# A change to a kernel

A Trainium2 kernel in raw Bass. Each change is traced through the code before it is run; then its result is given, and at the end why.

## The inputs

From the reference program:

~~~python
kernel_name = 'mk_adaln_ffn_d1_seqx_r8_2f0212'
~~~

The reference program's inputs, by name, type and shape:

~~~text
x: float32 [128, 32, 512]
itok_B_78_3631: int32 [128]
L0_cond_log_dt: float32 [32]
L0_cond_C: float32 [32, 64, 2]
L0_cond_log_A_real: float32 [32, 64]
L0_cond_A_imag: float32 [32, 64]
L0_cond_D: float32 [32]
L0_ffn_gate_w: float32 [1376, 512]
L0_ffn_up_w: float32 [1376, 512]
L0_ffn_down_w: float32 [512, 1376]
L0_ffn_gate_w_scale: float32 []
L0_ffn_up_w_scale: float32 []
L0_ffn_down_w_scale: float32 []
L0_ffn_gate_in_scale: float32 []
L0_ffn_up_in_scale: float32 []
L0_ffn_down_in_scale: float32 []
~~~

## The kernel

This version passes the check below. Parts that the changes do not touch are left out, as marked.

~~~python
from contextlib import ExitStack
import math
import numpy as np
import concourse.bass as bass
from concourse import mybir
F32 = mybir.dt.float32
F32R = mybir.dt.float32r
BF16 = mybir.dt.bfloat16
I32 = mybir.dt.int32
ALU = mybir.AluOpType
ACT = mybir.ActivationFunctionType
P = 128
B, C, L = 128, 32, 512
N = 64
I = 1376
HB = 4
NBLK = C // HB
TOK = HB * B
LB = L // P
CH = -(-I // P)
TAIL = I - (CH - 1) * P
PAIRS = (CH + 1) // 2
KA, KB = 16, 32
ANGLE, DECAY, SIN, SIN_HALF = 13, 14, 3, 7
M = KB + KA
JC = C // 2
FIRST = 2
LATE = JC - FIRST
LEN0, UNIT, STEPS = M + 1, M + 1 + 4, M + 1 + 4 + KA
CONSTS = STEPS + M
PADK = P - 1
ROW = 640
K_GROUPS = [slice(0, FIRST), slice(FIRST, 6), slice(6, JC)]
WARM = (1, 2, 6)
EARLY, MIDDLE = 2 * P, 5 * P
READ = 1
EMPTY = 2
UP20 = 2.0 ** 20
DOWN20 = 2.0 ** -20
FLOOR = 1.5 * 2.0 ** -6
TOP = 448.0 * 2.0 ** -20
MAGIC = 1.5 * 2.0 ** 23
LOG2E = 1.4426950408889634
LN2_HI = 0.693145751953125
LN2_LO = 0.6931471805599453 - LN2_HI
INV_2PI = 1.0 / (2 * math.pi)
TURN = 6.283185
PI2_1 = 6.28125
PI2_2 = 2 * math.pi - PI2_1
PI_IN = 3.1415925
def width(c):
    return P if c < CH - 1 else TAIL
def pair_rows(e):
    return (P, 2) if e < PAIRS - 1 else (TAIL, 1)
def adaln_ffn_kernel(nc, xT, xn, params, scales, unit, stepped, wg_d, wu_d, wd_d, out):
    kpad = nc.dram_tensor("kpad_scratch", (C, ROW), F32, kind="Internal")
    toep_d = bass.AP(kpad, 0, [[HB * ROW, NBLK], [1, P], [ROW, HB], [1, L]])
    with ExitStack() as ctx:
        def sb(name, shape, dt=F32):
            return ctx.enter_context(nc.sbuf_tensor(name, shape, dt))
        def sem(name):
            return ctx.enter_context(nc.semaphore(name))
        def bank(name):
            return ctx.enter_context(nc.psum_tensor(name, [P, 512], F32))
        gate_ps = [bank(f"gate_ps{i}") for i in range(2)]
        up_ps = [bank(f"up_ps{i}") for i in range(2)]
        down_ps = [bank(f"down_ps{i}") for i in range(2)]
        y_ps = [bank(f"y_ps{i}") for i in range(2)]
        wg = sb("wg", [P, LB, I], BF16)
        wu = sb("wu", [P, LB, I], BF16)
        wd = sb("wd", [P, CH, L], BF16)
        prm = sb("prm", [P, 6 * JC + CONSTS])
        sl = sb("sl", [P, 6 + B])
        dsk, cst = prm[:, 5 * JC:6 * JC], prm[:, 6 * JC:]
        scl, leni = sl[:, 0:6], sl[:, 6:].bitcast(I32)
        mask = sb("mask", [P, LB, B])
        fac = sb("fac", [P, 10])
        R_GATE, R_UP, S_GATE, S_UP, S_DOWN, R_DOWN, T_UP, D_GATE, D_UP = range(9)
        sm = sb("sm", [P, 40, JC])
        zrow = sb("zrow", [C, P])
        toep = [sb(f"toep{i}", [P, HB, L]) for i in range(2)]
        xt = [sb(f"xt{i}", [P, HB, L]) for i in range(2)]
        res = [sb(f"res{i}", [P, HB, L]) for i in range(2)]
        ym = [sb(f"ym{i}", [P, L]) for i in range(2)]
        yv = [sb(f"yv{i}", [P, 2, L]) for i in range(2)]
        yc = [sb(f"yc{i}", [P, 2, L]) for i in range(2)]
        yt = [sb(f"yt{i}", [P, 2, L]) for i in range(2)]
        yq = [sb(f"yq{i}", [P, 2, LB, TOK], BF16) for i in range(2)]
        sil = [sb(f"sil{i}", [P, TOK]) for i in range(2)]
        hv = [sb(f"hv{i}", [P, 2, TOK]) for i in range(2)]
        hc = [sb(f"hc{i}", [P, 2, TOK]) for i in range(2)]
        ht = [sb(f"ht{i}", [P, 2, TOK]) for i in range(2)]
        hq = [sb(f"hq{i}", [P, CH, TOK], BF16) for i in range(2)]
        def inside(tile, lo, *shape):
            flat = tile[:].rearrange("p a b -> p (a b)")
            flat = flat if flat.dtype == F32 else flat.bitcast(F32)
            flat = flat[:, lo:lo + math.prod(shape)]
            if len(shape) == 3:
                return flat.rearrange("p (j t m) -> p j t m", t=shape[1], m=shape[2])
            return flat.rearrange("p (j m) -> p j m", m=shape[1])
        turns, whole = inside(res[0], 0, JC, M), inside(res[0], JC * M, JC, M)
# ... lines 102 to 112 left out
        params_in, scales_in = sem("params_in"), sem("scales_in")
        gate_in, up_in = sem("gate_in"), sem("up_in")
        middle_in, weights_in, down_in = sem("middle_in"), sem("weights_in"), sem("down_in")
        xt_in = [sem(f"xt_in{i}") for i in range(2)]
        conv_in = [sem(f"conv_in{i}") for i in range(2)]
        copied = [sem(f"copied{i}") for i in range(2)]
        added = [sem(f"added{i}") for i in range(2)]
        xlast_in = sem("xlast_in")
        chain = sem("chain")
        zeros_set, zeros_in, k_stored = sem("zeros_set"), sem("zeros_in"), [sem(f"k_stored{i}") for i in range(len(K_GROUPS))]
        toep_first = [sem(f"toep_first{m}") for m in range(2 * HB)]
        unit_in, decay_ready, dec_ready = sem("unit_in"), sem("decay_ready"), sem("dec_ready")
        turned_ready, turned_copied, dec_arg_ready = sem("turned_ready"), sem("turned_copied"), sem("dec_arg_ready")
        angle_ready, sines_ready = sem("angle_ready"), sem("sines_ready")
        turns_ready, abs_turns_ready, wave_ready = sem("turns_ready"), sem("abs_turns_ready"), sem("wave_ready")
        g_ready, masks_ready, fac_ready = sem("g_ready"), sem("masks_ready"), sem("fac_ready")
        gain_chain, norm_ready, gain_ready = sem("gain_chain"), sem("norm_ready"), sem("gain_ready")
        k_ready, k_copied = sem("k_ready"), sem("k_copied")
        k_first = sem("k_first")
        gate_ready, up_ready, silu_done = sem("gate_ready"), sem("up_ready"), sem("silu_done")
        prod_done, abs_ready = sem("prod_done"), sem("abs_ready")
        t_done, hr_done, hq_ready = sem("t_done"), sem("hr_done"), sem("hq_ready")
        y_ready, ym_done, yscaled = sem("y_ready"), sem("ym_done"), sem("yscaled")
        yc_first, y_first, ym_first, yv_first = sem("yc_first"), sem("y_first"), sem("ym_first"), sem("yv_first")
        yt_done, yr_done, yq_ready = sem("yt_done"), sem("yr_done"), sem("yq_ready")
        down_ready, out_done, last_done = sem("down_ready"), sem("out_done"), sem("last_done")
        stored = sem("stored")
        def at_least(eng, s, v):
            if not (isinstance(v, int) and v <= 0):
                eng.wait_ge(s, v)
        def k_in_bank(i, half):
            js = K_GROUPS[i]
            bank, lo = (down_ps, gate_ps, down_ps)[i][half], (0, 0, 2 * KB)[i]
            return bank[0:KA, lo:lo + (js.stop - js.start) * KB].rearrange("p (j b) -> p j b", b=KB)
        def rows_of_k(i, half):
            return krow[:].rearrange("p (j f) b -> p j f b", f=2)[:, K_GROUPS[i], half]
        def late_half(part):
            return slice(FIRST + part * LATE // 2, FIRST + (part + 1) * LATE // 2)
        def arg_in_bank(part):
            return gate_ps[part][:, 0:LATE // 2 * M].rearrange("p (j m) -> p j m", m=M)
        def first_bank(half):
            return up_ps[0] if half else y_ps[0]
        def last_bank(t, cols):
            return gate_ps[0] if cols.start else (y_ps[0], y_ps[1], down_ps[0], down_ps[1])[t]
        block = ctx.enter_context(nc.Block())
        @block.sync
        def _(sp):
            sp.dma_start(prm[:], params).then_inc(params_in, 16)
            sp.dma_start(sl[:], scales).then_inc(scales_in, 16)
            sp.wait_ge(zeros_set, 1)
            sp.dma_start(bass.AP(kpad, 0, [[ROW, C], [1, PADK]]), zrow[:, 0:PADK]).then_inc(zeros_in, 16)
            sp.dma_start(unit_tile[:, 0], unit).then_inc(unit_in, 16)
            sp.dma_start(by_step, stepped).then_inc(unit_in, 16)
            def load_x_t(g, par):
                sp.dma_start(xt[par][:], xT[g]).then_inc(xt_in[par], 16)
            def load_toep(g, par):
                sp.dma_start(toep[par][:], toep_d[g]).then_inc(conv_in[par], 16)
            def copy_x(g, par):
                sp.dma_start(out[:, bass.ts(g, HB), :], xn[:, bass.ts(g, HB), :]).then_inc(copied[par], 16)
            load_x_t(0, 0)
            load_x_t(1, 1)
            def store_k(b):
                lo, n = 2 * K_GROUPS[b].start, 2 * (K_GROUPS[b].stop - K_GROUPS[b].start)
                if b:
                    sp.wait_ge(k_copied, 2 * b)
                else:
                    sp.wait_ge(k_first, 2)
                sp.dma_start(bass.AP(kpad, lo * ROW + PADK, [[KB, KA], [ROW, n], [1, KB]]),
                             krow[:, lo:lo + n, :]).then_inc(k_stored[b], 16)
# ... lines 182 to 191 left out
            def next_conv(g, par):
                at_least(sp, y_ready, HB * (g - 1))
                load_x_t(g, par)
                load_toep(g, par)
# ... lines 196 to 211 left out
            for t, part, cols in LAST_PARTS:
                sp.wait_ge(last_done, t + part + 1)
                sp.dma_start(out[:, HB * (NBLK - 1) + t, cols], xt[0][:, t, cols]).then_inc(stored, 16)
            sp.wait_ge(stored, 16 * len(LAST_PARTS))
        @block.gpsimd
        def _(pool):
            nc.gpsimd.memset(zrow[:], 0.0).then_inc(zeros_set, 1)
            pool.wait_ge(zeros_in, 16)
            pool.wait_ge(scales_in, 16)
            pool.dma_start(wg[:, :, 0:EARLY], wg_d[:, :, 0:EARLY]).then_inc(gate_in, 16)
            pool.dma_start(wu[:, :, 0:EARLY], wu_d[:, :, 0:EARLY]).then_inc(up_in, 16)
            def s(i, n=1):
                return sm[:, i:i + n, :]
            pool.wait_ge(decay_ready, 1)
            nc.gpsimd.tensor_tensor(s(31, 2), s(37, 2), s(9).broadcast_to([P, 2, JC]), ALU.mult)
            nc.gpsimd.tensor_tensor(s(27), s(9), s(9), ALU.mult).then_inc(gain_chain, 1)
            pool.wait_ge(gain_chain, 1)
            nc.gpsimd.tensor_tensor(s(27), s(27), s(28), ALU.add).then_inc(norm_ready, 1)
            nc.gpsimd.tensor_tensor(s(33), s(30), s(31), ALU.subtract)
            nc.gpsimd.tensor_tensor(s(34), s(29), s(32), ALU.add).then_inc(gain_ready, 1)
            for k in range(LB):
                masked = nc.gpsimd.tensor_scalar(mask[:, k, :], leni, cst[:, LEN0 + k:LEN0 + k + 1], None, ALU.is_gt)
            masked.then_inc(masks_ready, 1)
            pool.wait_ge(toep_first[HB - 1], 16)
            pool.dma_start(wg[:, :, EARLY:MIDDLE], wg_d[:, :, EARLY:MIDDLE]).then_inc(middle_in, 16)
            pool.dma_start(wu[:, :, EARLY:MIDDLE], wu_d[:, :, EARLY:MIDDLE]).then_inc(middle_in, 16)
            pool.dma_start(wg[:, :, MIDDLE:], wg_d[:, :, MIDDLE:]).then_inc(weights_in, 16)
            pool.dma_start(wu[:, :, MIDDLE:], wu_d[:, :, MIDDLE:]).then_inc(weights_in, 16)
            pool.wait_ge(toep_first[2 * HB - 1], 16)
            pool.dma_start(wd[:, 0:CH - 1, :],
                           wd_d[0:(CH - 1) * P, :].rearrange("(k p) n -> p k n", p=P)).then_inc(down_in, 16)
            pool.dma_start(wd[0:TAIL, CH - 1, :], wd_d[(CH - 1) * P:I, :]).then_inc(down_in, 16)
            def add_to_x(g, par, half):
                at_least(pool, out_done, EMPTY + HB * (g + 1))
                at_least(pool, copied[par], 16 * (half + 1))
                pool.dma_start(out[:, bass.ts(g, HB), :], res[par][:], accum_op=ALU.add).then_inc(added[par], 16)
            add_to_x(0, 0, 0)
            with pool.Fori(0, (NBLK - 4) // 2) as j:
# ... lines 250 to 252 left out
            add_to_x(NBLK - 2, 0, (NBLK - 2) // 2)
            pool.wait_ge(added[0], 16 * (NBLK // 2))
            pool.wait_ge(added[1], 16 * (NBLK // 2 - 1))
        @block.scalar
        def _(act):
            act.wait_ge(zeros_set, 1)
            nc.scalar.activation(sil[0][0:C, 0:1], zrow[:, 0:1], ACT.Exp)
            act.wait_ge(params_in, 16)
            act.wait_ge(decay_ready, 1)
            for j in range(FIRST):
                nc.scalar.activation(dec[:, j], cst[:, 0:M], ACT.Exp, scale=sm[:, DECAY, j:j + 1]).then_inc(dec_ready, 1)
            act.wait_ge(turned_ready, 1)
            nc.scalar.copy(decay_t[:, 0], y_ps[0][0:LATE, 0:P]).then_inc(turned_copied, 1)
            act.wait_ge(angle_ready, 1)
            nc.scalar.activation(sm[:, SIN, :], sm[:, ANGLE, :], ACT.Sin)
            nc.scalar.activation(sm[:, SIN_HALF, :], sm[:, ANGLE, :], ACT.Sin, scale=0.5).then_inc(sines_ready, 1)
            def waves(i):
                js = K_GROUPS[i]
                act.wait_ge(turns_ready, i + 1)
                nc.scalar.activation(whole[:, js], turns[:, js], ACT.Abs).then_inc(abs_turns_ready, 1)
                nc.scalar.activation(wave[:, js, 1], turns[:, js], ACT.Sin, scale=-TURN)
                act.wait_ge(abs_turns_ready, i + 1)
                nc.scalar.activation(wave[:, js, 0], whole[:, js], ACT.Sin, bias=cst[:, M:M + 1],
                                     scale=-TURN).then_inc(wave_ready, 1)
            def copy_k(i):
                for half in range(2):
                    act.wait_ge(k_ready, 2 * i + half + 1)
                    nc.scalar.copy(rows_of_k(i, half), k_in_bank(i, half)).then_inc(k_copied, 1)
            waves(0)
            for part in range(2):
                act.wait_ge(dec_arg_ready, part + 1)
                nc.scalar.activation(dec[:, late_half(part)], arg_in_bank(part), ACT.Exp).then_inc(dec_ready, 1)
            nc.scalar.activation(sil[0][0:C, 0:1], zrow[:, 0:1], ACT.Silu)
            waves(1)
            waves(2)
            copy_k(1)
            def scale_y(g, h):
                m = HB * g + h
                q = h % 2
                at_least(act, ym_done, m + 1)
                at_least(act, yt_done, m - 1)
                nc.scalar.activation(yv[q][:, 0, :], ym[q][:], ACT.Copy, scale=fac[:, D_GATE:D_GATE + 1])
                nc.scalar.activation(yv[q][:, 1, :], ym[q][:], ACT.Copy, scale=fac[:, D_UP:D_UP + 1])
            def magnitude_y(g, h):
                m = HB * g + h
                q = h % 2
                at_least(act, yr_done, m - 1)
                gate = nc.scalar.activation(yc[q][:, 0, :], ym[q][:], ACT.Abs, scale=fac[:, R_GATE:R_GATE + 1])
                if isinstance(m, int) and m == 0:
                    gate.then_inc(yc_first, 1)
                nc.scalar.activation(yc[q][:, 1, :], ym[q][:], ACT.Abs,
                                     scale=fac[:, R_UP:R_UP + 1]).then_inc(yscaled, 1)
            def abs_prod(m, e, n):
                w, k = pair_rows(e)
                at_least(act, prod_done, n)
                at_least(act, hr_done, m - 1)
                nc.scalar.activation(hc[e % 2][0:w, 0:k], hv[e % 2][0:w, 0:k], ACT.Abs, scale=UP20).then_inc(abs_ready, 1)
            def down_scaled(g, par, half, t):
                if t == 0:
                    at_least(act, copied[par], 16 * (half + 1))
                at_least(act, down_ready, READ + HB * g + t + 1)
                nc.scalar.activation(res[par][:, t, :], down_ps[t % 2][:], ACT.Copy,
                                     scale=fac[:, S_DOWN:S_DOWN + 1]).then_inc(out_done, 1)
            def slots(g, par, half, first, ahead):
                for c in range(CH):
# ... lines 318 to 321 left out
                    at_least(act, prod_done, n - 1)
                    nc.scalar.activation(sil[b][0:w, :], gate_ps[b][0:w, :], ACT.Silu,
                                         scale=fac[0:w, S_GATE:S_GATE + 1]).then_inc(silu_done, 1)
                    if c in OUT_SLOTS[:-1] and not first:
                        down_scaled(g - 1, 1 - par, half, OUT_SLOTS.index(c))
                    if c == 1 and not first:
                        abs_prod(PAIRS * g - 1, PAIRS - 1, n - 1)
                    if c and c % 2 == 0:
                        abs_prod(PAIRS * g + c // 2 - 1, c // 2 - 1, n)
                    if ahead and c in MAGNITUDE_PLAN and not (first and MAGNITUDE_PLAN[c][1] == 0):
                        magnitude_y(g + 1, MAGNITUDE_PLAN[c][1])
                    if ahead and c in SCALE_PLAN and not (first and SCALE_PLAN[c][1] == 0):
                        scale_y(g + 1, SCALE_PLAN[c][1])
                    if c == OUT_SLOTS[-1] and not first:
                        down_scaled(g - 1, 1 - par, half, HB - 1)
            act.wait_ge(fac_ready, 1)
            for h in range(HB):
                if h:
                    scale_y(0, h)
                else:
                    cols = slice(0, L // 2)
                    act.wait_ge(ym_first, 1)
                    nc.scalar.activation(yv[0][:, 0, cols], ym[0][:, cols], ACT.Copy,
                                         scale=fac[:, D_GATE:D_GATE + 1]).then_inc(yv_first, 1)
                    nc.scalar.activation(yv[0][:, 1, cols], ym[0][:, cols], ACT.Copy,
                                         scale=fac[:, D_UP:D_UP + 1]).then_inc(yv_first, 1)
                    act.wait_ge(ym_done, 1)
                magnitude_y(0, h)
            copy_k(2)
# ... lines 351 to 361 left out
        def _(pe):
            pe.wait_ge(params_in, 16)
            def unit_terms(i):
                js = K_GROUPS[i]
                for half in range(2):
                    row = slice(N * half, N * half + 1)
                    unit_row = cst[row, UNIT:UNIT + KA]
                    if i == 0:
                        nc.tensor.matmul(k_in_bank(0, half), unit_row, dsk_first[row], start=True, stop=False)
                    else:
                        nc.tensor.matmul(k_in_bank(i, half)[:, :, 0], unit_row, dsk[row, js],
                                         start=False, stop=True).then_inc(k_ready, 1)
            def k_of(i):
                js = K_GROUPS[i]
                pe.wait_ge(g_ready, i + 1)
                for j in range(js.start, js.stop):
                    for t in range(2):
# ... lines 379 to 387 left out
            def warm_small(count):
                for n in range(count):
                    nc.tensor.matmul(y_ps[n % 2][:, 0:6 * JC + CONSTS], prm[:, 0:P], prm[:], start=True, stop=True)
            def warm(count):
                for n in range(count):
                    nc.tensor.matmul(y_ps[n % 2][:], wg[:, 0, 0:P], wg[:, 0:2, 0:EARLY], start=True, stop=True)
# ... lines 394 to 409 left out
            def conv(g, par, half, h, distances):
# ... lines 411 to 422 left out
                if d == 2:
                    last.then_inc(y_ready, 1)
            def down_part(g, par, c):
                for t, k in DOWN_ORDER[HB * c:HB * (c + 1)]:
                    w = width(k)
                    if t == 0:
                        at_least(pe, hq_ready, PAIRS * g + k // 2 + 1)
                    if k == 0:
                        at_least(pe, out_done, EMPTY + HB * g + t - 1)
                    mm = nc.tensor.matmul(down_ps[t % 2][:], hq[par][0:w, k, t * P:(t + 1) * P],
                                          wd[0:w, k, :], start=(k == 0), stop=(k == CH - 1))
                    if k == CH - 1:
                        mm.then_inc(down_ready, 1)
            def by_channel(h):
                pe.wait_ge(yq_ready, h + 1)
                cols = slice(h * B, (h + 1) * B)
                for c in range(2):
                    for ps, wt, version, ready in ((gate_ps, wg, 0, gate_ready), (up_ps, wu, 1, up_ready)):
                        for k in range(LB):
                            mm = nc.tensor.matmul(ps[c][:, cols], wt[:, k, c * P:(c + 1) * P],
                                                  yq[0][:, version, k, cols], start=(k == 0), stop=(k == LB - 1))
                        if h == HB - 1:
                            mm.then_inc(ready, 1)
            def beside(g, par, half, c, down, ahead):
                for step, h, distances in CONV_PLAN.get(c, ()):
                    if step <= ahead and (down or (step, h) != (1, 1)):
                        conv(g + step, (par + step) % 2, half + (1 if step == 2 else par), h, distances)
                if down:
                    down_part(g - 1, 1 - par, c)
# ... lines 452 to 477 left out
            for half, hi in enumerate((L // 2, L)):
                lo = half * L // 2
                for d in range(hi // P):
                    out_lo = max(lo, d * P)
                    last = nc.tensor.matmul(first_bank(half)[:, out_lo:hi], toep[0][:, 0, d * P:(d + 1) * P],
                                            xt[0][:, 0, out_lo - d * P:hi - d * P], start=(d == 0),
                                            stop=(d == hi // P - 1))
                last.then_inc(y_ready if half else y_first, 1)
            for h in range(1, HB):
                conv(0, 0, 0, h, [0, 1, 3, 2])
# ... lines 488 to 497 left out
            slots(0, 0, 0, False, 2)
            pe.wait_ge(k_copied, 2 * (len(K_GROUPS) - 1))
            pe.wait_ge(down_in, 32)
            with pe.Fori(0, (NBLK - 4) // 2) as j:
# ... lines 502 to 507 left out
            for t, chunks, cols in ((0, range(6), full), (1, range(6), full), (0, range(6, 8), full), (1, range(6, 8), full),
# ... lines 509 to 511 left out
                for k in chunks:
# ... lines 513 to 519 left out
                    if k == CH - 1:
                        mm.then_inc(down_ready, 1)
        @block.vector
        def _(dve):
            v = nc.vector
            done = [0]
            def did(ins):
                done[0] += 1
                ins.then_inc(chain, 1)
                return done[0]
            def after(tag):
                dve.wait_ge(chain, tag)
            def link(ins):
                after(did(ins))
            def s(i, n=1):
                return sm[:, i:i + n, :]
            def f(i):
                return fac[:, i:i + 1]
            def sc(i):
                return scl[:, i:i + 1]
            v.memset(fac[:], 0.0).then_inc(out_done, EMPTY)
            dve.wait_ge(params_in, 16)
            pr = prm[:, 0:5 * JC].rearrange("p (f h) -> p f h", f=5)
            ai, cc = pr[:, 2:3, :], pr[:, 3:5, :]
            dt, ar, decay = s(8), s(9), s(DECAY)
            thetas, kt, r = s(15, 3), s(0, 3), s(10, 3)
            x, kx, rx, qx, two_x, rt_x = s(19), s(20), s(21), s(22), s(23), s(24)
            expm1, norm, ai2 = s(25), s(27), s(28)
            c_ai, g, c2 = s(29, 2), s(33, 2), s(37, 2)
            sr, si, g_sr, g_si = s(35), s(36), s(29, 2), s(31, 2)
            def both(ap):
                return ap.broadcast_to([P, 2, JC])
            ex, ek, er, er2, two_k = pr[:, 0:2, :], s(0, 2), s(2, 2), s(4, 2), s(6, 2)
            even, odd = s(10, 2), s(19, 2)
            e = did(v.tensor_scalar(ex, ex, -87.0, 88.0, ALU.max, ALU.min))
            v.tensor_scalar(c2, cc, 2.0, None, ALU.mult)
            after(e)
            e = did(v.tensor_scalar(ek, ex, LOG2E, MAGIC, ALU.mult, ALU.add))
            v.tensor_tensor(ai2, ai, ai, ALU.mult)
            after(e)
            e = did(v.tensor_scalar(ek, ek, MAGIC, None, ALU.subtract))
            v.tensor_tensor(c_ai, c2, both(ai), ALU.mult)
            after(e)
            e = did(v.scalar_tensor_tensor(er, ek, -LN2_HI, ex, ALU.mult, ALU.add))
            v.tensor_scalar(two_k.bitcast(I32), ek, 127.0, 2.0 ** 23, ALU.add, ALU.mult)
            after(e)
            e = did(v.scalar_tensor_tensor(er, ek, -LN2_LO, er, ALU.mult, ALU.add))
            after(e)
            e = did(v.tensor_tensor(er2, er, er, ALU.mult))
            after(e)
            v.tensor_scalar(odd, er2, 1.0 / math.factorial(7), 1.0 / math.factorial(5), ALU.mult, ALU.add)
            e = did(v.tensor_scalar(even, er2, 1.0 / math.factorial(6), 1.0 / math.factorial(4), ALU.mult, ALU.add))
            after(e)
            v.tensor_tensor(odd, odd, er2, ALU.mult)
            e = did(v.tensor_tensor(even, even, er2, ALU.mult))
            after(e)
            v.scalar_tensor_tensor(odd, odd, 1.0 / math.factorial(3), er2, ALU.add, ALU.mult)
            e = did(v.scalar_tensor_tensor(even, even, 1.0 / math.factorial(2), er2, ALU.add, ALU.mult))
            after(e)
            e = did(v.scalar_tensor_tensor(odd, odd, 1.0, er, ALU.add, ALU.mult))
            after(e)
            e = did(v.tensor_tensor(odd, odd, even, ALU.add))
            after(e)
            e = did(v.scalar_tensor_tensor(s(8, 2), odd, 1.0, two_k, ALU.add, ALU.mult))
            after(e)
            v.scalar_tensor_tensor(decay, ar, -1.0, dt, ALU.mult, ALU.mult).then_inc(decay_ready, 1)
            a = did(v.tensor_tensor(s(15, 2), both(ai), both(dt), ALU.mult))
            after(a)
            a = did(v.tensor_scalar(s(17), s(15), float(KB), None, ALU.mult))
            dve.wait_ge(decay_ready, 1)
            b = did(v.tensor_scalar(x, decay, -87.0, None, ALU.max))
            def in_steps(ap):
                return ap.rearrange("p j (t m) -> p j t m", m=KA)
            def tau_by_j(js):
                return r[:, :, js].rearrange("p t (j o) -> p j t o", o=1).broadcast_to([P, js.stop - js.start, 3, KA])
            def steps(js):
                table = cst[:, STEPS:CONSTS].rearrange("p (o t m) -> p o t m", o=1, m=KA)
                return table.broadcast_to([P, js.stop - js.start, 3, KA])
            def decayed(i):
                js = K_GROUPS[i]
                n = js.stop - js.start
                dve.wait_ge(wave_ready, i + 1)
                dve.wait_ge(dec_ready, FIRST if i == 0 else FIRST + 2)
                return did(v.tensor_tensor(wave[:, js], wave[:, js],
                                           dec[:, js].rearrange("p j (t m) -> p j t m", t=1).broadcast_to([P, n, 2, M]),
                                           ALU.mult))
# ... lines 606 to 622 left out
            v.tensor_scalar(s(ANGLE), s(10), PI_IN, -PI_IN, ALU.min, ALU.max).then_inc(angle_ready, 1)
            js = K_GROUPS[0]
            a = did(v.tensor_tensor(in_steps(turns[:, js]), tau_by_j(js), steps(js), ALU.mult))
            after(b)
            b = did(v.tensor_scalar(qx, rx, 1.0 / math.factorial(7), None, ALU.mult))
            after(a)
            a = did(v.tensor_scalar(whole[:, js], turns[:, js], MAGIC, MAGIC, ALU.add, ALU.subtract))
            after(b)
            b = did(v.scalar_tensor_tensor(qx, qx, 1.0 / math.factorial(6), rx, ALU.add, ALU.mult))
            after(a)
            v.tensor_tensor(turns[:, js], turns[:, js], whole[:, js], ALU.subtract).then_inc(turns_ready, 1)
            after(b)
            b = did(v.scalar_tensor_tensor(qx, qx, 1.0 / math.factorial(5), rx, ALU.add, ALU.mult))
            v.tensor_scalar(two_x.bitcast(I32), kx, 127.0, 2.0 ** 23, ALU.add, ALU.mult)
            after(b)
            b = did(v.scalar_tensor_tensor(qx, qx, 1.0 / math.factorial(4), rx, ALU.add, ALU.mult))
            after(b)
            b = did(v.scalar_tensor_tensor(qx, qx, 1.0 / math.factorial(3), rx, ALU.add, ALU.mult))
            v.tensor_tensor(rt_x, rx, two_x, ALU.mult)
            after(b)
            b = did(v.scalar_tensor_tensor(qx, qx, 1.0 / math.factorial(2), rx, ALU.add, ALU.mult))
            dve.wait_ge(norm_ready, 1)
            v.reciprocal(norm, norm)
            after(b)
            b = did(v.scalar_tensor_tensor(qx, qx, 1.0, rt_x, ALU.add, ALU.mult))
            after(b)
            b = did(v.scalar_tensor_tensor(expm1, two_x, -1.0, qx, ALU.add, ALU.add))
            dve.wait_ge(gain_ready, 1)
            v.tensor_tensor(g, g, both(norm), ALU.mult)
            dve.wait_ge(sines_ready, 1)
            a = did(v.scalar_tensor_tensor(sr, s(SIN_HALF), -2.0, s(SIN_HALF), ALU.mult, ALU.mult))
            after(b)
            b = did(v.scalar_tensor_tensor(si, expm1, 1.0, s(SIN), ALU.add, ALU.mult))
            after(a)
            a = did(v.scalar_tensor_tensor(sr, expm1, 1.0, sr, ALU.add, ALU.mult))
            after(b)
            b = did(v.tensor_tensor(g_si, g, both(si), ALU.mult))
            after(a)
            a = did(v.tensor_tensor(sr, sr, expm1, ALU.add))
            damped = [decayed(0)]
            after(a)
            a = did(v.tensor_tensor(g_sr, g, both(sr), ALU.mult))
            after(a)
            v.tensor_tensor(s(38), s(29), s(32), ALU.add)
            a = did(v.tensor_tensor(s(39), s(31), s(30), ALU.subtract))
            def pair_by_j(ap, js, m):
                n = js.stop - js.start
                return ap[:, :, js].rearrange("p (o t) j -> p j t o", t=1).broadcast_to([P, n, 2, m])
            def g_of(i):
                js = K_GROUPS[i]
                w = damped[i]
                after(a)
                after(w)
                v.tensor_tensor(gu[:, js], wave[:, js, :, KB:], pair_by_j(s(38), js, KA), ALU.mult)
                w = did(v.tensor_tensor(gv[:, js], wave[:, js, :, KB:], pair_by_j(s(39), js, KA), ALU.mult))
                after(w)
                v.tensor_tensor(gk[:, js, 0], gu[:, js, 0], gv[:, js, 1], ALU.add)
                v.tensor_tensor(gk[:, js, 1], gv[:, js, 0], gu[:, js, 1], ALU.subtract).then_inc(g_ready, 1)
            g_of(0)
            js = K_GROUPS[1]
            w = did(v.tensor_tensor(in_steps(turns[:, js]), tau_by_j(js), steps(js), ALU.mult))
            dve.wait_ge(scales_in, 16)
            v.reciprocal(f(R_GATE), sc(0))
            after(w)
            w = did(v.tensor_scalar(whole[:, js], turns[:, js], MAGIC, MAGIC, ALU.add, ALU.subtract))
            v.reciprocal(f(R_UP), sc(1))
            v.reciprocal(f(R_DOWN), sc(2)).then_inc(down_ready, READ)
            after(w)
            v.tensor_tensor(turns[:, js], turns[:, js], whole[:, js], ALU.subtract).then_inc(turns_ready, 1)
            v.scalar_tensor_tensor(f(S_GATE), sc(0), UP20, sc(3), ALU.mult, ALU.mult)
            v.tensor_tensor(f(T_UP), sc(1), sc(4), ALU.mult)
            for half in range(2):
                dve.wait_ge(k_ready, half + 1)
                v.tensor_copy(rows_of_k(0, half), k_in_bank(0, half)).then_inc(k_first, 1)
            js = K_GROUPS[2]
            w = did(v.tensor_tensor(in_steps(turns[:, js]), tau_by_j(js), steps(js), ALU.mult))
            v.scalar_tensor_tensor(f(S_DOWN), sc(2), UP20, sc(5), ALU.mult, ALU.mult)
            after(w)
            w = did(v.tensor_scalar(whole[:, js], turns[:, js], MAGIC, MAGIC, ALU.add, ALU.subtract))
            v.tensor_tensor(f(S_UP), f(T_UP), f(R_DOWN), ALU.mult)
            v.tensor_scalar(f(D_GATE), f(R_GATE), DOWN20, None, ALU.mult)
            after(w)
            v.tensor_tensor(turns[:, js], turns[:, js], whole[:, js], ALU.subtract).then_inc(turns_ready, 1)
            v.tensor_scalar(f(D_UP), f(R_UP), DOWN20, None, ALU.mult).then_inc(fac_ready, 1)
            for i in range(1, len(K_GROUPS)):
                damped.append(decayed(i))
                g_of(i)
            dve.wait_ge(fac_ready, 1)
            dve.wait_ge(masks_ready, 1)
            def mask_y(g, h):
                m = HB * g + h
                q = h % 2
                at_least(dve, y_ready, m + 1)
                at_least(dve, yscaled, m - 1)
                v.tensor_tensor(ym[q][:], y_ps[q][:], mask[:].rearrange("p k b -> p (k b)"),
                                ALU.mult).then_inc(ym_done, 1)
            def sum_y(g, h):
                m = HB * g + h
                q = h % 2
                at_least(dve, yscaled, m + 1)
                v.scalar_tensor_tensor(yt[q][:], yc[q][:], FLOOR, yv[q][:], ALU.max, ALU.add).then_inc(yt_done, 1)
            def yq_of(par, h):
                return yq[par][:, :, :, h * B:(h + 1) * B].rearrange("p v k b -> p (v k) b")
            def round_y(g, par, h):
                m = HB * g + h
                q = h % 2
                at_least(dve, yt_done, m + 1)
                at_least(dve, up_ready, CH * (g - 1))
                v.scalar_tensor_tensor(yq_of(par, h), yc[q][:].rearrange("p v (k b) -> p (v k) b", k=LB), FLOOR,
                                       yt[q][:].rearrange("p v (k b) -> p (v k) b", k=LB), ALU.max, ALU.subtract,
                                       reverse1=True).then_inc(yr_done, 1)
            def clip_y(g, par, h):
                at_least(dve, yr_done, HB * g + h + 1)
                v.tensor_scalar(yq_of(par, h), yq_of(par, h), TOP, -TOP, ALU.min, ALU.max).then_inc(yq_ready, 1)
            def product(n, m, par, c):
                b, w = (par + c) % 2, width(c)
                at_least(dve, silu_done, n + 1)
                at_least(dve, up_ready, n + 1)
                if c % 2 == 0:
                    at_least(dve, t_done, m - 1)
                v.scalar_tensor_tensor(hv[c // 2 % 2][0:w, c % 2], up_ps[b][0:w, :], fac[0:w, S_UP:S_UP + 1],
                                       sil[b][0:w, :], ALU.mult, ALU.mult).then_inc(prod_done, 1)
            def rounded_sum(m, e):
                w, k = pair_rows(e)
                at_least(dve, abs_ready, m + 1)
                at_least(dve, hr_done, m - 1)
                v.scalar_tensor_tensor(ht[e % 2][0:w, 0:k], hc[e % 2][0:w, 0:k], FLOOR, hv[e % 2][0:w, 0:k],
                                       ALU.max, ALU.add).then_inc(t_done, 1)
            def rounded(m, g, par, e):
                w, k = pair_rows(e)
                at_least(dve, t_done, m + 1)
                if e == 0:
                    at_least(dve, down_ready, READ + HB * (g - 1))
                v.scalar_tensor_tensor(hq[par][0:w, 2 * e:2 * e + k, :], hc[e % 2][0:w, 0:k], FLOOR,
                                       ht[e % 2][0:w, 0:k], ALU.max, ALU.subtract, reverse1=True).then_inc(hr_done, 1)
            def clip(m, par, e):
                w, k = pair_rows(e)
                at_least(dve, hr_done, m + 1)
                part = hq[par][0:w, 2 * e:2 * e + k, :]
                v.tensor_scalar(part, part, TOP, -TOP, ALU.min, ALU.max).then_inc(hq_ready, 1)
            def residual(t, ps, part, cols):
                if t == 0:
                    dve.wait_ge(xlast_in, 16)
                dve.wait_ge(down_ready, READ + HB * (NBLK - 1) + t + part + 1)
                v.scalar_tensor_tensor(xt[0][:, t, cols], ps[:, cols], f(S_DOWN), xt[0][:, t, cols],
                                       ALU.mult, ALU.add).then_inc(last_done, 1)
            def left_over(g, par, c, before):
                last = PAIRS * g - 1
                if c == 0:
                    if PAIRS - 3 not in before.values():
                        rounded(last - 2, g - 1, 1 - par, PAIRS - 3)
                    rounded(last - 1, g - 1, 1 - par, PAIRS - 2)
                if c == 1:
                    clip(last - 2, 1 - par, PAIRS - 3)
                    clip(last - 1, 1 - par, PAIRS - 2)
                    rounded_sum(last, PAIRS - 1)
                    rounded(last, g - 1, 1 - par, PAIRS - 1)
                    clip(last, 1 - par, PAIRS - 1)
# ... lines 781 to 816 left out
            def sum_half(part):
                dve.wait_ge(yv_first, part + 1)
                dve.wait_ge(yscaled if part else yc_first, 1)
                last = v.scalar_tensor_tensor(yt[0][:, part], yc[0][:, part], FLOOR, yv[0][:, part], ALU.max, ALU.add)
                if part:
                    last.then_inc(yt_done, 1)
            for half, computed in enumerate((y_first, y_ready)):
                cols = slice(half * L // 2, (half + 1) * L // 2)
# ... lines 825 to 827 left out
                if half:
                    masked.then_inc(ym_done, 1)
                    dve.wait_ge(ym_done, 1)
                    v.tensor_scalar(yv[0][:, 0, cols], ym[0][:, cols], f(D_GATE), None, ALU.mult)
                    link(v.tensor_scalar(yv[0][:, 1, cols], ym[0][:, cols], f(D_UP), None, ALU.mult))
                else:
                    masked.then_inc(ym_first, 1)
            sum_half(0)
            mask_y(0, 1)
# ... lines 837 to 851 left out
            sum_y(1, 0)
            dve.wait_ge(k_ready, 2 * len(K_GROUPS))
            slots(0, 0, 2, None, H_BEHIND)
            for stored_k in k_stored:
# ... lines 856 to 863 left out
            rounded(last - 1, NBLK - 1, 1, PAIRS - 2)
            rounded_sum(last, PAIRS - 1)
            clip(last - 1, 1, PAIRS - 2)
            rounded(last, NBLK - 1, 1, PAIRS - 1)
            clip(last, 1, PAIRS - 1)
            for t, part, cols in LAST_PARTS:
                residual(t, last_bank(t, cols), part, cols)
CONV_PLAN = {
    7: [(2, 0, [0])], 8: [(2, 0, [1, 3])], 9: [(2, 0, [2]), (2, 1, [0])], 10: [(2, 1, [1, 3])],
    0: [(1, 1, [2])], 1: [(1, 2, [0])], 2: [(1, 2, [1, 3])], 3: [(1, 2, [2]), (1, 3, [0])],
    4: [(1, 3, [1, 3])], 5: [(1, 3, [2])],
}
MASK_PLAN = {0: 1, 3: 2, 5: 3}
SCALE_PLAN = {0: (1, 0), 1: (1, 1), 4: (1, 2), 6: (1, 3)}
MAGNITUDE_PLAN = {1: (1, 0), 2: (1, 1), 5: (1, 2), 7: (1, 3)}
SUM_PLAN = {2: 0, 3: 1, 6: 2, 9: 3}
ROUND_PLAN = {4: 0, 5: 1, 7: 2, 9: 3}
H_BEHIND = {3: 0, 7: 1, 10: 2}
H_EVEN = {3: 0, 7: 1, 9: 2, 10: 3}
H_LAST = {3: 0, 5: 1, 7: 2, 9: 3}
OUT_SLOTS = [5, 7, 9, 10]
DOWN_ORDER = [(t, k) for tiles, chunks in (((0, 1), range(6)), ((0, 1), range(6, CH)), ((2, 3), range(CH)))
              for t in tiles for k in chunks]
LAST_PARTS = [(0, 0, slice(0, L)), (1, 0, slice(0, L)), (2, 0, slice(0, L)),
              (HB - 1, 0, slice(0, 3 * P)), (HB - 1, 1, slice(3 * P, L))]
def trig_constants():
    t = np.zeros((P, CONSTS), np.float32)
    t[:, 0:KB] = np.arange(KB)
    t[:, KB:M] = KB * np.arange(KA)
    t[:, M] = math.pi / 2
    t[:, LEN0:UNIT] = np.arange(P)[:, None] + P * np.arange(LB)[None, :]
    t[:, STEPS:] = np.concatenate([np.arange(KB), np.arange(KA)]) / (2 * math.pi)
    t[0, UNIT] = t[N, UNIT] = 1.0
    return t
def kernel(**inputs):
# ... lines 899 to 904 left out
    def by_channel(z):
        return z.reshape(JC, 2, N).transpose(1, 2, 0).reshape(P, JC)
# ... lines 907 to 918 left out
    def by_k(w):
        return w.T.reshape(LB, P, I).transpose(1, 0, 2)
# ... lines 921 to 926 left out
    args = [nc.dram_tensor(k, z.shape, mybir.dt.from_np(z.dtype), kind="ExternalInput").ap() for k, z in arrays.items()]
    args.append(nc.dram_tensor("out", (B, C, L), F32, kind="ExternalOutput").ap())
# ... lines 929 to 932 left out
~~~

## The check

Each version is built for the chip and then run in the instruction-level simulator with its race detector on. The run must end, and the outputs must be finite and agree with the reference within bounds. A version can fail by a data race, a semaphore race, a deadlock, NaN or inf, wrong values, a read of memory that it has not written, or a refusal by the build. The simulator fills memory that was never written with NaN and refuses most reads of bytes that still belong to an earlier tile.

## Change 1, to the kernel above

~~~diff
--- before.py
+++ after.py
@@ -31,7 +31,7 @@
 PADK = P - 1
 ROW = 640
 K_GROUPS = [slice(0, FIRST), slice(FIRST, 6), slice(6, JC)]
-WARM = (1, 2, 6)
+WARM = (1, 1, 5)
 EARLY, MIDDLE = 2 * P, 5 * P
 READ = 1
 EMPTY = 2
@@ -73,6 +73,7 @@
         sl = sb("sl", [P, 6 + B])
         dsk, cst = prm[:, 5 * JC:6 * JC], prm[:, 6 * JC:]
         scl, leni = sl[:, 0:6], sl[:, 6:].bitcast(I32)
+        lenf = sb("lenf", [P, B])
         mask = sb("mask", [P, LB, B])
         fac = sb("fac", [P, 10])
         R_GATE, R_UP, S_GATE, S_UP, S_DOWN, R_DOWN, T_UP, D_GATE, D_UP = range(9)
@@ -125,7 +126,7 @@
         turned_ready, turned_copied, dec_arg_ready = sem("turned_ready"), sem("turned_copied"), sem("dec_arg_ready")
         angle_ready, sines_ready = sem("angle_ready"), sem("sines_ready")
         turns_ready, abs_turns_ready, wave_ready = sem("turns_ready"), sem("abs_turns_ready"), sem("wave_ready")
-        g_ready, masks_ready, fac_ready = sem("g_ready"), sem("masks_ready"), sem("fac_ready")
+        g_ready, scales_ready, fac_ready = sem("g_ready"), sem("scales_ready"), sem("fac_ready")
         gain_chain, norm_ready, gain_ready = sem("gain_chain"), sem("norm_ready"), sem("gain_ready")
         k_ready, k_copied = sem("k_ready"), sem("k_copied")
         k_first = sem("k_first")
@@ -223,15 +224,13 @@
             def s(i, n=1):
                 return sm[:, i:i + n, :]
             pool.wait_ge(decay_ready, 1)
-            nc.gpsimd.tensor_tensor(s(31, 2), s(37, 2), s(9).broadcast_to([P, 2, JC]), ALU.mult)
             nc.gpsimd.tensor_tensor(s(27), s(9), s(9), ALU.mult).then_inc(gain_chain, 1)
+            nc.gpsimd.tensor_tensor(s(31, 2), s(37, 2), s(9).broadcast_to([P, 2, JC]), ALU.mult).then_inc(gain_chain, 1)
             pool.wait_ge(gain_chain, 1)
             nc.gpsimd.tensor_tensor(s(27), s(27), s(28), ALU.add).then_inc(norm_ready, 1)
-            nc.gpsimd.tensor_tensor(s(33), s(30), s(31), ALU.subtract)
+            pool.wait_ge(gain_chain, 2)
+            nc.gpsimd.tensor_tensor(s(33), s(31), s(30), ALU.subtract)
             nc.gpsimd.tensor_tensor(s(34), s(29), s(32), ALU.add).then_inc(gain_ready, 1)
-            for k in range(LB):
-                masked = nc.gpsimd.tensor_scalar(mask[:, k, :], leni, cst[:, LEN0 + k:LEN0 + k + 1], None, ALU.is_gt)
-            masked.then_inc(masks_ready, 1)
             pool.wait_ge(toep_first[HB - 1], 16)
             pool.dma_start(wg[:, :, EARLY:MIDDLE], wg_d[:, :, EARLY:MIDDLE]).then_inc(middle_in, 16)
             pool.dma_start(wu[:, :, EARLY:MIDDLE], wu_d[:, :, EARLY:MIDDLE]).then_inc(middle_in, 16)
@@ -282,7 +281,8 @@
             for part in range(2):
                 act.wait_ge(dec_arg_ready, part + 1)
                 nc.scalar.activation(dec[:, late_half(part)], arg_in_bank(part), ACT.Exp).then_inc(dec_ready, 1)
-            nc.scalar.activation(sil[0][0:C, 0:1], zrow[:, 0:1], ACT.Silu)
+            act.wait_ge(fac_ready, 1)
+            nc.scalar.activation(sil[0][:, 0:1], fac[:, 0:1], ACT.Silu)
             waves(1)
             waves(2)
             copy_k(1)
@@ -334,7 +334,7 @@
                         scale_y(g + 1, SCALE_PLAN[c][1])
                     if c == OUT_SLOTS[-1] and not first:
                         down_scaled(g - 1, 1 - par, half, HB - 1)
-            act.wait_ge(fac_ready, 1)
+            act.wait_ge(scales_ready, 1)
             for h in range(HB):
                 if h:
                     scale_y(0, h)
@@ -545,14 +545,13 @@
             thetas, kt, r = s(15, 3), s(0, 3), s(10, 3)
             x, kx, rx, qx, two_x, rt_x = s(19), s(20), s(21), s(22), s(23), s(24)
             expm1, norm, ai2 = s(25), s(27), s(28)
-            c_ai, g, c2 = s(29, 2), s(33, 2), s(37, 2)
-            sr, si, g_sr, g_si = s(35), s(36), s(29, 2), s(31, 2)
+            c_ai, c2, h = s(29, 2), s(37, 2), s(33, 2)
+            h_cos, h_sin, turned, cos1 = s(29, 2), s(31, 2), s(35, 2), s(26)
             def both(ap):
                 return ap.broadcast_to([P, 2, JC])
-            ex, ek, er, er2, two_k = pr[:, 0:2, :], s(0, 2), s(2, 2), s(4, 2), s(6, 2)
-            even, odd = s(10, 2), s(19, 2)
+            ex, ek, er, eq, two_k = pr[:, 0:2, :], s(0, 2), s(2, 2), s(4, 2), s(6, 2)
             e = did(v.tensor_scalar(ex, ex, -87.0, 88.0, ALU.max, ALU.min))
-            v.tensor_scalar(c2, cc, 2.0, None, ALU.mult)
+            v.tensor_scalar(c2, cc, -2.0, None, ALU.mult)
             after(e)
             e = did(v.tensor_scalar(ek, ex, LOG2E, MAGIC, ALU.mult, ALU.add))
             v.tensor_tensor(ai2, ai, ai, ALU.mult)
@@ -561,26 +560,35 @@
             v.tensor_tensor(c_ai, c2, both(ai), ALU.mult)
             after(e)
             e = did(v.scalar_tensor_tensor(er, ek, -LN2_HI, ex, ALU.mult, ALU.add))
+            after(e)
+            e = did(v.scalar_tensor_tensor(er, ek, -LN2_LO, er, ALU.mult, ALU.add))
             v.tensor_scalar(two_k.bitcast(I32), ek, 127.0, 2.0 ** 23, ALU.add, ALU.mult)
             after(e)
-            e = did(v.scalar_tensor_tensor(er, ek, -LN2_LO, er, ALU.mult, ALU.add))
-            after(e)
-            e = did(v.tensor_tensor(er2, er, er, ALU.mult))
-            after(e)
-            v.tensor_scalar(odd, er2, 1.0 / math.factorial(7), 1.0 / math.factorial(5), ALU.mult, ALU.add)
-            e = did(v.tensor_scalar(even, er2, 1.0 / math.factorial(6), 1.0 / math.factorial(4), ALU.mult, ALU.add))
-            after(e)
-            v.tensor_tensor(odd, odd, er2, ALU.mult)
-            e = did(v.tensor_tensor(even, even, er2, ALU.mult))
-            after(e)
-            v.scalar_tensor_tensor(odd, odd, 1.0 / math.factorial(3), er2, ALU.add, ALU.mult)
-            e = did(v.scalar_tensor_tensor(even, even, 1.0 / math.factorial(2), er2, ALU.add, ALU.mult))
-            after(e)
-            e = did(v.scalar_tensor_tensor(odd, odd, 1.0, er, ALU.add, ALU.mult))
-            after(e)
-            e = did(v.tensor_tensor(odd, odd, even, ALU.add))
-            after(e)
-            e = did(v.scalar_tensor_tensor(s(8, 2), odd, 1.0, two_k, ALU.add, ALU.mult))
+            e = did(v.tensor_scalar(eq, er, 1.0 / math.factorial(7), None, ALU.mult))
+            dve.wait_ge(scales_in, 16)
+            v.reciprocal(f(R_GATE), sc(0))
+            after(e)
+            e = did(v.scalar_tensor_tensor(eq, eq, 1.0 / math.factorial(6), er, ALU.add, ALU.mult))
+            v.reciprocal(f(R_UP), sc(1))
+            after(e)
+            e = did(v.scalar_tensor_tensor(eq, eq, 1.0 / math.factorial(5), er, ALU.add, ALU.mult))
+            v.reciprocal(f(R_DOWN), sc(2)).then_inc(down_ready, READ)
+            after(e)
+            e = did(v.scalar_tensor_tensor(eq, eq, 1.0 / math.factorial(4), er, ALU.add, ALU.mult))
+            v.scalar_tensor_tensor(f(S_GATE), sc(0), UP20, sc(3), ALU.mult, ALU.mult)
+            after(e)
+            e = did(v.scalar_tensor_tensor(eq, eq, 1.0 / math.factorial(3), er, ALU.add, ALU.mult))
+            v.tensor_tensor(f(T_UP), sc(1), sc(4), ALU.mult)
+            after(e)
+            e = did(v.scalar_tensor_tensor(eq, eq, 1.0 / math.factorial(2), er, ALU.add, ALU.mult))
+            v.scalar_tensor_tensor(f(S_DOWN), sc(2), UP20, sc(5), ALU.mult, ALU.mult)
+            after(e)
+            e = did(v.scalar_tensor_tensor(eq, eq, 1.0, er, ALU.add, ALU.mult))
+            v.tensor_tensor(f(S_UP), f(T_UP), f(R_DOWN), ALU.mult)
+            v.tensor_scalar(f(D_GATE), f(R_GATE), DOWN20, None, ALU.mult)
+            after(e)
+            e = did(v.scalar_tensor_tensor(s(8, 2), eq, 1.0, two_k, ALU.add, ALU.mult))
+            v.tensor_scalar(f(D_UP), f(R_UP), DOWN20, None, ALU.mult).then_inc(fac_ready, 1)
             after(e)
             v.scalar_tensor_tensor(decay, ar, -1.0, dt, ALU.mult, ALU.mult).then_inc(decay_ready, 1)
             a = did(v.tensor_tensor(s(15, 2), both(ai), both(dt), ALU.mult))
@@ -634,37 +642,38 @@
             after(b)
             b = did(v.scalar_tensor_tensor(qx, qx, 1.0 / math.factorial(5), rx, ALU.add, ALU.mult))
             v.tensor_scalar(two_x.bitcast(I32), kx, 127.0, 2.0 ** 23, ALU.add, ALU.mult)
+            dve.wait_ge(norm_ready, 1)
+            c = did(v.reciprocal(norm, norm))
             after(b)
             b = did(v.scalar_tensor_tensor(qx, qx, 1.0 / math.factorial(4), rx, ALU.add, ALU.mult))
+            v.tensor_tensor(rt_x, rx, two_x, ALU.mult)
             after(b)
             b = did(v.scalar_tensor_tensor(qx, qx, 1.0 / math.factorial(3), rx, ALU.add, ALU.mult))
-            v.tensor_tensor(rt_x, rx, two_x, ALU.mult)
+            dve.wait_ge(gain_ready, 1)
+            after(c)
+            c = did(v.tensor_tensor(h, h, both(norm), ALU.mult))
             after(b)
             b = did(v.scalar_tensor_tensor(qx, qx, 1.0 / math.factorial(2), rx, ALU.add, ALU.mult))
-            dve.wait_ge(norm_ready, 1)
-            v.reciprocal(norm, norm)
+            dve.wait_ge(sines_ready, 1)
+            a = did(v.scalar_tensor_tensor(cos1, s(SIN_HALF), -2.0, s(SIN_HALF), ALU.mult, ALU.mult))
             after(b)
             b = did(v.scalar_tensor_tensor(qx, qx, 1.0, rt_x, ALU.add, ALU.mult))
+            after(c)
+            c = did(v.tensor_tensor(h_sin, h, both(s(SIN)), ALU.mult))
+            after(a)
+            a = did(v.tensor_tensor(h_cos, h, both(cos1), ALU.mult))
             after(b)
             b = did(v.scalar_tensor_tensor(expm1, two_x, -1.0, qx, ALU.add, ALU.add))
-            dve.wait_ge(gain_ready, 1)
-            v.tensor_tensor(g, g, both(norm), ALU.mult)
-            dve.wait_ge(sines_ready, 1)
-            a = did(v.scalar_tensor_tensor(sr, s(SIN_HALF), -2.0, s(SIN_HALF), ALU.mult, ALU.mult))
-            after(b)
-            b = did(v.scalar_tensor_tensor(si, expm1, 1.0, s(SIN), ALU.add, ALU.mult))
-            after(a)
-            a = did(v.scalar_tensor_tensor(sr, expm1, 1.0, sr, ALU.add, ALU.mult))
-            after(b)
-            b = did(v.tensor_tensor(g_si, g, both(si), ALU.mult))
-            after(a)
-            a = did(v.tensor_tensor(sr, sr, expm1, ALU.add))
+            after(a)
+            v.tensor_tensor(s(35), s(29), s(32), ALU.subtract)
+            a = did(v.tensor_tensor(s(36), s(31), s(30), ALU.add))
             damped = [decayed(0)]
-            after(a)
-            a = did(v.tensor_tensor(g_sr, g, both(sr), ALU.mult))
-            after(a)
-            v.tensor_tensor(s(38), s(29), s(32), ALU.add)
-            a = did(v.tensor_tensor(s(39), s(31), s(30), ALU.subtract))
+            after(b)
+            after(a)
+            v.scalar_tensor_tensor(h_cos, both(expm1), 1.0, turned, ALU.add, ALU.mult)
+            a = did(v.tensor_tensor(h_sin, both(expm1), h, ALU.mult))
+            after(a)
+            a = did(v.tensor_tensor(s(38, 2), h_cos, h_sin, ALU.add))
             def pair_by_j(ap, js, m):
                 n = js.stop - js.start
                 return ap[:, :, js].rearrange("p (o t) j -> p j t o", t=1).broadcast_to([P, n, 2, m])
@@ -681,34 +690,30 @@
             g_of(0)
             js = K_GROUPS[1]
             w = did(v.tensor_tensor(in_steps(turns[:, js]), tau_by_j(js), steps(js), ALU.mult))
-            dve.wait_ge(scales_in, 16)
-            v.reciprocal(f(R_GATE), sc(0))
+            last = did(v.tensor_copy(lenf[:], leni))
             after(w)
             w = did(v.tensor_scalar(whole[:, js], turns[:, js], MAGIC, MAGIC, ALU.add, ALU.subtract))
-            v.reciprocal(f(R_UP), sc(1))
-            v.reciprocal(f(R_DOWN), sc(2)).then_inc(down_ready, READ)
-            after(w)
-            v.tensor_tensor(turns[:, js], turns[:, js], whole[:, js], ALU.subtract).then_inc(turns_ready, 1)
-            v.scalar_tensor_tensor(f(S_GATE), sc(0), UP20, sc(3), ALU.mult, ALU.mult)
-            v.tensor_tensor(f(T_UP), sc(1), sc(4), ALU.mult)
             for half in range(2):
                 dve.wait_ge(k_ready, half + 1)
                 v.tensor_copy(rows_of_k(0, half), k_in_bank(0, half)).then_inc(k_first, 1)
+            after(w)
+            v.tensor_tensor(turns[:, js], turns[:, js], whole[:, js], ALU.subtract).then_inc(turns_ready, 1)
             js = K_GROUPS[2]
             w = did(v.tensor_tensor(in_steps(turns[:, js]), tau_by_j(js), steps(js), ALU.mult))
-            v.scalar_tensor_tensor(f(S_DOWN), sc(2), UP20, sc(5), ALU.mult, ALU.mult)
+            after(last)
+            v.tensor_scalar(mask[:, 0, :], lenf[:], cst[:, LEN0:LEN0 + 1], None, ALU.is_gt)
             after(w)
             w = did(v.tensor_scalar(whole[:, js], turns[:, js], MAGIC, MAGIC, ALU.add, ALU.subtract))
-            v.tensor_tensor(f(S_UP), f(T_UP), f(R_DOWN), ALU.mult)
-            v.tensor_scalar(f(D_GATE), f(R_GATE), DOWN20, None, ALU.mult)
+            v.tensor_scalar(mask[:, 1, :], lenf[:], cst[:, LEN0 + 1:LEN0 + 2], None, ALU.is_gt)
             after(w)
             v.tensor_tensor(turns[:, js], turns[:, js], whole[:, js], ALU.subtract).then_inc(turns_ready, 1)
-            v.tensor_scalar(f(D_UP), f(R_UP), DOWN20, None, ALU.mult).then_inc(fac_ready, 1)
-            for i in range(1, len(K_GROUPS)):
-                damped.append(decayed(i))
-                g_of(i)
-            dve.wait_ge(fac_ready, 1)
-            dve.wait_ge(masks_ready, 1)
+            damped.append(decayed(1))
+            g_of(1)
+            v.tensor_scalar(mask[:, 2, :], lenf[:], cst[:, LEN0 + 2:LEN0 + 3], None, ALU.is_gt)
+            v.tensor_scalar(mask[:, 3, :], lenf[:], cst[:, LEN0 + 3:LEN0 + 4], None, ALU.is_gt).then_inc(scales_ready, 1)
+            damped.append(decayed(2))
+            g_of(2)
+            dve.wait_ge(scales_ready, 1)
             def mask_y(g, h):
                 m = HB * g + h
                 q = h % 2
@@ -876,7 +881,7 @@
 MASK_PLAN = {0: 1, 3: 2, 5: 3}
 SCALE_PLAN = {0: (1, 0), 1: (1, 1), 4: (1, 2), 6: (1, 3)}
 MAGNITUDE_PLAN = {1: (1, 0), 2: (1, 1), 5: (1, 2), 7: (1, 3)}
-SUM_PLAN = {2: 0, 3: 1, 6: 2, 9: 3}
+SUM_PLAN = {2: 0, 3: 1, 6: 2, 8: 3}
 ROUND_PLAN = {4: 0, 5: 1, 7: 2, 9: 3}
 H_BEHIND = {3: 0, 7: 1, 10: 2}
 H_EVEN = {3: 0, 7: 1, 9: 2, 10: 3}
~~~

### Trace

1. Hunks, in order.
 - `WARM` goes from (1, 2, 6) to (1, 1, 5): fewer warm matmuls into `y_ps`.
 - New SBUF tile `lenf` [P, B] F32. `masks_ready` is replaced by `scales_ready`.
 - Pool: the square of s(9) comes first, then the product into s(31..32), now with `gain_chain`; a wait for 2 is added; s(33) has its sign turned; the four mask instructions leave.
 - ACT: the Silu table warm-up reads `fac[:, 0:1]` after `fac_ready`; the later wait is on `scales_ready`.
 - DVE exp: a Horner chain in `eq` = s(4, 2) replaces even/odd, with the `fac` columns computed between its steps; `c2` is scaled by -2.
 - DVE gain: `norm`, `h`, `h_cos`, `h_sin`, `turned`, `cos1` = s(26); `rt_x` moves one step up.
 - DVE groups 1 and 2: `lenf` copy, masks, new place for the first k copies.
 - `SUM_PLAN` 9 becomes 8 for h = 3.

2. WARM and `lenf`. The warm loops carry no increment, so their count feeds no semaphore in the printed lines. `lenf` adds 512 bytes per partition. The printed large tiles (weights 33280, toep/xt/res 49152, y tiles 45056, sil/h tiles 51200, small ones about 6.5 KB) come to about 185 KB against roughly 208 KiB usable. The growth is small.

3. Pool. s(27) = s(9)² increments `gain_chain` to 1, and s(31, 2) increments it to 2. The wait for 1 covers s(27) before it is updated. The wait for 2 covers s(31..32) before both s(33) and s(34). c2, c_ai and ai2 were issued on DVE before `decay_ready` was raised. Both increments come from one queue, so the wait for 1 is met first by the square. Covered by `pool.wait_ge(gain_chain, 2)`.

4. Are the signs right? Let g0 = 2(c1·ai − c0·ar) and g1 = 2(c0·ai + c1·ar) be the old pair. With c2 = −2c, s(33) = s(31) − s(30) = g0 and s(34) = s(29) + s(32) = −g1. With C = cosθ − 1, s(35) = g0·C + g1·sin and s(36) = g0·sin − g1·C. With E = expm1 + 1, s(38) = E·s(35) + (E−1)·g0 = g0(E·C + E − 1) + g1·E·sin, the old value. s(39) = E·s(36) − (E−1)·g1 = g0·E·sin − g1(E·C + E − 1), also the old value. The algebra holds.

5. Exp chain. Starting at er/7!, each step adds the next 1/n! and multiplies by er; the last, `(eq + 1.0) * er`, gives exp(er) − 1, and `(eq + 1) * two_k` gives the exponential. `two_k` follows the second `er`; the next `after(e)` covers only that `er`, but later eq instructions issued behind `two_k` are waited on. Values agree.

6. `fac` columns. S_UP reads T_UP and R_DOWN. T_UP is issued before the 1/2! step, whose tag is waited on before S_UP is issued. D_GATE and D_UP read reciprocals several tags old. `scales_in` is waited on before `sc(0)`. ACT reads `fac[:, 0:1]` after `fac_ready`, carried by D_UP, the last write. Its write `sil[0][:, 0:1]` precedes any printed use of `sil` by DVE. Ordered.

7. qx section, one instruction at a time. Call the tag of the 1/5! step T.
 - `b = did(... factorial(5) ...)`: tag T.
 - `v.tensor_scalar(two_x.bitcast(I32), kx, ...)`: writes s(23), no increment.
 - `dve.wait_ge(norm_ready, 1)`: incremented by Pool, from work that depends only on `decay_ready` and Pool's own chain.
 - `c = did(v.reciprocal(norm, norm))`: tag T+1.
 - `after(b)`: waits for T, which was issued before `two_x`.
 - `b = did(... factorial(4) ...)`: tag T+2.
 - `v.tensor_tensor(rt_x, rx, two_x, ALU.mult)`: reads s(23).
 Does any wait between the write and the read of s(23) cover the write? T predates it. `norm_ready` is Pool's. T+1 is not waited on until `after(c)` before `h`, and T+2 not until after `rt_x` has been issued. So nothing orders them.

8. Is that order needed on one engine? The Trainium skill's VectorE page says the DRAIN does not make a same-engine read-after-write safe, and that a same-engine read-after-write needs a semaphore. It also measures that one intervening DVE op removes the stale read on silicon; two stand here (reciprocal, qx). That speaks for the values, not for a recorded order, which the race detector tracks. Before the change, `after(b)` on the 1/4! tag stood between `two_x` and `rt_x`, because `rt_x` came after the 1/3! step. The move removed exactly that edge.

9. Rest of the gain section. `h` is after `after(c)` and `gain_ready`. `cos1` has tag a, waited on before `h_cos`. `h_sin` waits on h's tag. s(35)/s(36) wait on h_cos's tag, which was issued after `h_sin`. qx reads `rt_x` after later tags. The final writes over s(29..32) wait on s(36)'s tag, behind the reads. All have a tag between. Whether cut lines use s(26) is unseen.

10. Masks. `lenf` is copied with tag `last`; `after(last)` precedes mask 0. The int32 to fp32 copy converts values. Mask 3 carries `scales_ready`, and `dve.wait_ge(scales_ready, 1)` precedes `mask_y`. ACT's wait on it is met on every path.

11. Could the order deadlock? DVE waits for `k_ready` 1 and 2 before it raises `turns_ready` to 2. In the printed lines k group 0 needs `g_ready` 1, which `g_of(0)` has already raised. ACT sits at `fac_ready` (raised early) and then at `turns_ready` 2, which follows. The middle of `k_of` is cut; the printed lines show no cycle.

12. `SUM_PLAN`: DVE's sum of h = 3 at c = 8 needs `yscaled`, raised by ACT's magnitude at c = 7, which needs the `yr_done` of h = 1 (round at 5). The chain runs forward.

13. Weighing. One fault stands: s(23) is written by `two_x` and read by `rt_x` with no wait in between that covers the write. It is met on every schedule, early in the setup. The two instructions between make correct values likely, so the forecast is a data race report rather than wrong numbers. The remaining doubt is whether the detector treats two intervening DVE instructions as enough.

Verdict before the run: it fails with a data race (chance of passing: 17 in 100).

### Result

The version failed with a data race.

~~~text
RaceCondition: Single-core race (core 0)
READ(sm) without proper synchronization with prior op WRITE(sm) which is DVE instruction #47, but this READ is only synchronized with DVE instructions through #46.
Prior Instruction I-2515 : DVE TensorScalarPtr out=[dt.int32@sm_set+368:[[640, 128], [1, 16]]] in=[dt.float32@sm_set+320:[[640, 128], [1, 16]], 127, 8388608] op0=AluOpType.add reverse0=False op1=AluOpType.mult reverse1=False apply_transpose=False is_tensor_scalar_addr=False is_scalar_tensor_tensor=False is_tensor_tensor_scan=False negate_second_output=False 
Current Instruction I-2520 : DVE TensorTensor out=[dt.float32@sm_set+384:[[640, 128], [1, 16]]] in=[dt.float32@sm_set+336:[[640, 128], [1, 16]], dt.float32@sm_set+368:[[640, 128], [1, 16]]] op=AluOpType.mult 
~~~

## Trying a fix

Step 7 found it: instruction #47 is `two_x` writing s(23) at offset 368; the current read is `rt_x`, synchronized only through #46, the 1/5! step. `rt_x` must again follow the wait on the 1/4! tag, issued behind #47, which needs no new wait.

~~~diff
--- before.py
+++ after.py
@@ -647,7 +647,7 @@
             after(b)
             b = did(v.scalar_tensor_tensor(qx, qx, 1.0 / math.factorial(4), rx, ALU.add, ALU.mult))
+            after(b)
+            b = did(v.scalar_tensor_tensor(qx, qx, 1.0 / math.factorial(3), rx, ALU.add, ALU.mult))
             v.tensor_tensor(rt_x, rx, two_x, ALU.mult)
-            after(b)
-            b = did(v.scalar_tensor_tensor(qx, qx, 1.0 / math.factorial(3), rx, ALU.add, ALU.mult))
             dve.wait_ge(gain_ready, 1)
             after(c)
~~~

The wait on the 1/4! tag now stands between `two_x` and `rt_x`, and the 1/2! tag, issued behind `rt_x`, is waited on before the last qx step reads it. No count, tile or semaphore changes. The other printed chains have covering tags, and the gain algebra agrees. The remaining risk is a second fault that the early stop hid, such as a cut line using s(26) or the `SUM_PLAN` slot. Chance of passing: 85 in 100.

The patched version passed the check.

The pass confirms that the 1/4! wait before `rt_x` closes the reported pair, and that no second fault was hidden behind it in the simulator; the patched version was not run on a chip. It cures the fault without a new wait or count. It gives up one line's move: `rt_x` returns behind the 1/3! step, and the rest of the change stays. The 1/4! tag is not the only possible one: any wait before `rt_x` that covers `two_x` would order the pair. The run did not test each hunk alone.

## Why change 1 failed

A compute instruction without an increment is covered by a wait that counts an increment of a compute instruction issued after it on the same queue. The increment may be a `chain` tag or another semaphore's, and the wait may reach it through another engine that waited for it. Before the change, the wait on the 1/4! tag did that, since `rt_x` followed the 1/3! step.

The message counts DVE instructions in order ("through #46"), and the Trainium skill's VectorE page says that the DRAIN does not make a same-engine read-after-write safe. With two instructions between, a chip would probably still read correct values (not run).

The trace in hindsight. The forecast was right. Step 7 decided it by following tags T, T+1 and T+2 to "T predates it", and step 8 named the removed edge correctly.

The result settles the doubt of step 13: two intervening DVE instructions do not satisfy the detector. The patched version's pass supports the closings of steps 3 to 6, 9, 10 and 12 in the simulator. Steps 9, 11 and 12 leaned partly on left-out lines: uses of s(26), `k_of`, and the lines that use `SUM_PLAN`.

To carry over. When a reader moves closer to a compute writer that carries no increment, find a wait before the reader that counts an increment of a compute instruction issued after the writer on its queue, or give the writer an increment and wait for that. A wait on the step just before the writer does not cover it.
